# A change to a kernel

A Trainium2 kernel in raw Bass. Each change is traced through the code before it is run; then its result is given, and at the end why.

## The inputs

The reference program's inputs, by name, type and shape:

~~~text
x: float32 [64, 64, 1024]
cond_128: float32 [64, 128]
fside_S_0: float32 [64]
L0_cond_W0: float32 [128, 128]
L0_cond_b0: float32 [128]
L0_cond_W1: float32 [128, 128]
L0_cond_b1: float32 [128]
L0_cond_W2: float32 [128, 8]
L0_cond_b2: float32 [8]
L0_cond_weight: float32 [8, 64, 64, 1]
L0_cond_bias_k: float32 [8, 64]
L0_ffn_weight: float32 [1024, 1024]
L0_ffn_bias: float32 [1024]
L1_cond_weight: float32 [64, 16, 9]
L1_cond_c_weight: float32 [64, 128]
L1_ffn_W_q: int32 [1024, 1024]
L1_ffn_scale: float16 [1024, 8]
L1_ffn_zero: float16 [1024, 8]
L1_ffn_bias: float16 [1024]
~~~

## The kernel

This version passes the check below. Parts that the changes do not touch are left out, as marked.

~~~python
import concourse.bass as bass
from concourse import mybir
from contextlib import ExitStack
def adaln_ffn_kernel(nc, x, cond, fside, cw0, cb0, cw1, cb1, cw2, cb2, cwk, cbk,
                     f0w, f0b, convw, ctxw, f1q, f1s, f1z, f1b, out):
    fp32, bf16, fp16, i32 = mybir.dt.float32, mybir.dt.bfloat16, mybir.dt.float16, mybir.dt.int32
    ALU, ACT, AX = mybir.AluOpType, mybir.ActivationFunctionType, mybir.AxisListType
    B, C, L = x.shape
    P = 128
    T = B * C // P
    NB = P // C
    K = cwk.shape[0]
    D = cond.shape[1]
    CG, TAPS = convw.shape[1], convw.shape[2]
    G = C // CG
    R8 = P // CG
    S = L // R8
    PAD = TAPS // 2
    KT = L // P
    NG = f1s.shape[1]
    H = 512
# ... lines 22 to 27 stand in the diff
    ctx = ExitStack()
    with ctx:
        def sb(name, shape, dt):
            return ctx.enter_context(nc.sbuf_tensor(name, shape, dt))
# ... lines 32 to 48 stand in the diff
            return Y[:, n * L:(n + k) * L]
        def slot_dyn(t):
            return Y[:, bass.ds(t * L, L)]
        def mix_src(q, par, b):
            return ps[q][par * C:(par + 1) * C, :].rearrange("p (j t b) -> p b t j", t=T, b=NB)[:, b]
        def mix_dst(q, par, b):
            o = b * C + 16 * q + par
            return mixw[b * C:(b + 1) * C, :, o:o + 15:2]
        def held(eng, value):
            return value if isinstance(value, int) else eng.snap(value)
# ... lines 59 to 70 left out
        KF = C * C // KC
        wkf, wkr = slot(5)[:, 0:KF], slot(5)[:, KF:2 * KF]
        wkp = Y[:, 5 * L + 2 * KF:6 * L].bitcast(bf16)[:, 0:3 * KF].rearrange("p (e f) -> p e f", e=3)
        attp = Y[0:B, 6 * L:6 * L + 64].bitcast(bf16)[:, 0:KP].rearrange("p (j i k) -> p j i k", j=3, i=3)
        attr = Y[0:B, 6 * L + 64:6 * L + 64 + K]
        attpT = Y[0:KP, 6 * L + 128:6 * L + 160].bitcast(bf16)
        tapsf = slot(13).rearrange("p (o w) -> p o w", w=2 * R8)
        mlp = slot(9)
        W0_SLOT, W1_SLOT, W1C_SLOT = 20, 28, 30
        w0f = slot(W0_SLOT, 8).rearrange("p (r l) -> p r l", r=R8)
# ... lines 81 to 125 stand in the diff
        ones = work[0:1, 6400:6400 + P]
        ident_b = bias1[:, 0:P].bitcast(bf16)
        ident_h = bias1[:, P:2 * P]
# ... lines 129 to 135 stand in the diff
        zeroed = sem("zeroed")
        ident_made = sem("ident_made")
        ident_cast = sem("ident_cast")
        mlp_mm = sem("mlp_mm")
        mlp_ev = sem("mlp_ev")
# ... lines 141 to 151 left out
        rows_out = sem("rows_out")
        taps_split = sem("taps_split")
# ... lines 154 to 161 left out
        wT_ev = sem("wT_ev")
        mixed = sem("mixed")
        mixed_ev = sem("mixed_ev")
# ... lines 165 to 174 stand in the diff
        f0_done = sem("f0_done")
# ... lines 176 to 202 stand in the diff
            for i in range(3):
                sp.dma_start(wkp_d[:, i].rearrange("e k (c f) -> (k c) e f", c=KC), wkp).then_inc(wk_out, 16)
            sp.dma_start(xring[0], x_t[0]).then_inc(ld_x[0], 16)
            sp.dma_start(xring[1], x_t[1]).then_inc(ld_x[1], 16)
# ... lines 207 to 224 stand in the diff
                sp.dma_start(rowb3[:, n, :], row_bias_d[:, bass.ds(t + 4, 1), :]).then_inc(ld_rb[n], 16)
                sp.dma_start(xring[n], x_t[t + 4]).then_inc(ld_x[n], 16)
            def load_f1(row, n):
                sp.dma_start(w1i[:, n, :], f1q[bass.ds(row, P), :]).then_inc(ld_f1[n], 16)
            for t in range(12):
# ... lines 230 to 232 left out
                if t == 6:
                    sp.dma_start(zero16, f1z.rearrange("(n p) g -> p n g", p=P)).then_inc(ld["zs"], 16)
                    sp.dma_start(scale16, f1s.rearrange("(n p) g -> p n g", p=P)).then_inc(ld["zs"], 16)
                if t in (6, 8):
                    load_f1((t // 2 - 3) * P, t // 2 - 3)
            with sp.Fori(0, (KT - 2) // 2, 1) as i:
                for n in range(4):
                    next_tile(4 * i + 12 + n, n)
                    if n % 2 == 0:
                        settled()
                        sp.wait_ge(w1_cast, 2 * i + 1 + n // 2)
                        load_f1(2 * P * i + (2 + n // 2) * P, n // 2)
            for t in range(24, T - 4):
# ... lines 246 to 254 stand in the diff
                sp.dma_start(out_t[t], slot_dyn(t)).then_inc(stored, 16)
            def turn(t, n, conv_read):
                both, back = held(sp, 2 * t + 2), held(sp, 16 * t + 16)
                if conv_read is not None:
                    conv_read = held(sp, conv_read)
                sp.wait_ge(lo_done, both)
                sp.dma_start(split_d[n], split.rearrange("p r s e -> p (r s e)")).then_inc(split_out, 16)
                sp.wait_ge(split_out, back)
                if conv_read is not None:
# ... lines 264 to 299 stand in the diff
                sp.dma_start(out_t[T - 1, :, h * H:(h + 1) * H], slot(T - 1)[:, h * H:(h + 1) * H])\
                    .then_inc(stored, 16)
            sp.wait_ge(stored, 16 * (T + 1))
        @block.gpsimd
        def _(pool):
            nc.gpsimd.memset(ident[:, :], 0.0).then_inc(zeroed, 1)
            nc.gpsimd.memset(ones, 1.0).then_inc(zeroed, 1)
            pool.wait_ge(zeroed, 2)
            nc.gpsimd.affine_select(out=ident[:, :], in_=ident[:, :], compare_op=ALU.not_equal, fill=1.0, base=0,
                                    pattern=[[-1, P]], channel_multiplier=1).then_inc(ident_made, 1)
            nc.gpsimd.memset(tapsf, 0.0).then_inc(zeroed, 1)
            nc.gpsimd.memset(ones_b, 1.0).then_inc(zeroed, 1)
            pool.wait_ge(zeroed, 3)
            for r in range(R8):
                q = (r + PAD) % R8
# ... lines 315 to 320 stand in the diff
            for n in range(KT):
                if n < R8 // 2:
                    r = 2 * n
                    pool.wait_ge(w_chain, 3 * r + 3)
                    nc.gpsimd.tensor_tensor(w0c[:, r, :], w0f[:, r, :], wz[0], ALU.subtract).then_inc(w0q[0], 1)
                pool.wait_ge(w1_cast, n + 1)
                nc.gpsimd.tensor_tensor(grp(w1c[:, n, :]), grp(w1c[:, n, :]), wide(zero16[:, n, :]),
                                        ALU.subtract).then_inc(w1_step, 1)
                pool.wait_ge(w1_step, n + 1)
                nc.gpsimd.tensor_tensor(grp(w1c[:, n, :]), grp(w1c[:, n, :]), wide(scale16[:, n, :]),
# ... lines 331 to 356 stand in the diff
            nc.scalar.activation(gelu_probe, ident[:, 0:1], ACT.Gelu).then_inc(ident_cast, 1)
# ... lines 358 to 364 stand in the diff
            act.wait_ge(mlp_mm, 4)
            nc.scalar.activation(h1T, ps[2][:, 0:B], ACT.Gelu, bias=mb1).then_inc(mlp_ev, 1)
            act.wait_ge(mlp_ev, 5)
            nc.scalar.activation(ex, ps[3][0:B, 0:K], ACT.Exp, bias=nmax, accum_out=rsum).then_inc(mlp_ev, 1)
            act.wait_ge(mlp_mm, 6)
            nc.scalar.copy(attT, ps[4][0:K, 0:B]).then_inc(mlp_ev, 1)
            act.wait_ge(attp_mm, 1)
            nc.scalar.copy(attpT, ps[1][:, :].bitcast(bf16)[0:KP, 0:B]).then_inc(attp_ev, 1)
# ... lines 373 to 379 stand in the diff
                for b in range(NB):
                    ev = nc.scalar.copy(mix_dst(q, 0, b), mix_src(q, 0, b))
                ev.then_inc(mix_even, 1)
            def keep_mixed(t, m):
                for h in range(2):
                    act.wait_ge(mixed, 2 * t + h + 1)
                    nc.scalar.copy(Y[:, bass.ds((t + 2) * L + h * H, H)], ps[2 * m + h][:, :]).then_inc(mixed_ev, 1)
            def keep_turned(m, dst, dt, at):
                act.wait_ge(wT_mm, at + 1)
                pb = ps[4 + m][:, :].bitcast(dt).rearrange("p (k q) -> p k q", k=KT)
                nc.scalar.copy(dst, pb).then_inc(wT_ev, 1)
            def scale_w0(r):
                wr = Y[:, bass.ds((r + W0_SLOT) * L, L)]
                nc.scalar.activation(wr, wr, ACT.Copy, scale=w_mul).then_inc(w0v, 1)
            def cast_w1(n):
                act.wait_ge(ld_f1[n % 2], 16 * (n // 2) + 16)
                nc.scalar.copy(w1c[:, n, :], w1i[:, n % 2, :]).then_inc(w1_cast, 1)
# ... lines 397 to 403 left out
            act.wait_ge(taps_split, 4)
# ... lines 405 to 418 left out
            for n in range(KT - 1):
                if n == 2:
                    act.wait_ge(w1_cast, KT)
                keep_mixed(24 + n, n % 2)
                keep_turned(n % 4, f1T[:, :, n * P:(n + 1) * P], fp16, KT + n)
                if n == 1:
                    cast_w1(7)
# ... lines 426 to 463 stand in the diff
            yhi(T - 2, 0)
            yhi(T - 1, 1)
        def round_offset(dve, src, z, step, n0):
            nc.vector.tensor_scalar(z.bitcast(i32), src.bitcast(i32), 0x7F800000, 0x00400000,
                                    ALU.bitwise_and, ALU.bitwise_or).then_inc(step, 1)
            dve.wait_ge(step, n0 + 1)
            nc.vector.tensor_scalar(z, z, 1.5 * 2.0 ** -6, FP8_STEP, ALU.max, ALU.mult).then_inc(step, 1)
            dve.wait_ge(step, n0 + 2)
            nc.vector.tensor_tensor(src, src, z, ALU.add).then_inc(step, 1)
        def round_e4m3(dve, src, z, dst, step, n0, done):
            round_offset(dve, src, z, step, n0)
            dve.wait_ge(step, n0 + 3)
            nc.vector.tensor_tensor(dst, src, z, ALU.subtract).then_inc(done, 1)
        @block.vector
        def _(dve):
            dve.wait_ge(ld["wk"], 16)
            nc.vector.tensor_copy(wkp[:, 0, :], wkf).then_inc(wk_parts, 1)
            dve.wait_ge(wk_parts, 1)
            nc.vector.tensor_tensor(wkr, wkf, wkp[:, 0, :], ALU.subtract).then_inc(wk_parts, 1)
            dve.wait_ge(wk_parts, 2)
# ... lines 484 to 489 stand in the diff
            nc.vector.reciprocal(rinv, rsum).then_inc(mlp_ev, 1)
            dve.wait_ge(mlp_ev, 7)
            nc.vector.tensor_scalar(att, ex, rinv, None, ALU.mult).then_inc(mlp_ev, 1)
            thrice = lambda a: a.unsqueeze(1).to_broadcast([B, 3, K])
            dve.wait_ge(mlp_ev, 8)
            nc.vector.tensor_copy(attp[:, :, 0, :], thrice(att)).then_inc(att_parts, 1)
            dve.wait_ge(att_parts, 1)
            nc.vector.tensor_tensor(attr, att, attp[:, 0, 0, :], ALU.subtract).then_inc(att_parts, 1)
# ... lines 498 to 502 left out
            def scales(vmax, inv, mul, src, step, n0):
                nc.vector.tensor_scalar(vmax, src, 1e-12, None, ALU.max).then_inc(step, 1)
                dve.wait_ge(step, n0 + 1)
                nc.vector.tensor_scalar(inv, vmax, 1.0 / FP8_MAX, None, ALU.mult).then_inc(step, 1)
                dve.wait_ge(step, n0 + 2)
                nc.vector.reciprocal(mul, inv).then_inc(step, 1)
                dve.wait_ge(step, n0 + 3)
            dve.wait_ge(mlp_ev, 10)
            nc.vector.tensor_copy(mixp[:, 0, :], mixb).then_inc(bias_parts, 1)
            dve.wait_ge(bias_parts, 1)
            nc.vector.tensor_tensor(mixr, mixb, mixp[:, 0, :], ALU.subtract).then_inc(bias_parts, 1)
# ... lines 514 to 516 left out
            nc.vector.tensor_tensor(mixp[:, 2, :], mixr, mixp[:, 1, :], ALU.subtract).then_inc(bias_parts, 1)
            def largest_w0(h):
                dve.wait_ge(ld[f"f0_{h}"], 16)
                nc.vector.tensor_reduce(w_quarter[:, h:h + 1], w0f[:, 2 * h:2 * h + 2, :].rearrange("p r l -> p (r l)"),
                                        AX.X, ALU.max, apply_absolute_value=True).then_inc(w_red, 1)
# ... lines 522 to 526 left out
            def largest_mixed(t):
                dve.wait_ge(mixed_ev, 2 * t + 2)
                nc.vector.tensor_reduce(stat[:, bass.ds(t, 1)], slot_dyn(t + 2), AX.X, ALU.max,
                                        apply_absolute_value=True).then_inc(mixed_red, 1)
            dve.wait_ge(zeroed, 5)
            for q in range(4):
                place_odd(q)
            largest_w0(0)
            largest_mixed(0)
# ... lines 536 to 548 stand in the diff
            for t in range(4, 7):
                largest_mixed(t)
            largest_w0(3)
            dve.wait_ge(w_red, 4)
            nc.vector.tensor_reduce(w_part, w_quarter, AX.X, ALU.max).then_inc(w_red, 1)
# ... lines 554 to 556 left out
            nc.vector.tensor_reduce(w_all, ps[7][0:1, 0:P], AX.X, ALU.max).then_inc(w_red, 1)
            dve.wait_ge(w_pe, 2)
            scales(w_max, w_inv, w_mul, ps[7][:, 128:129], w_step, 0)
            for r in range(R8):
                if r >= 2:
                    dve.wait_ge(w0q[r % 2], r // 2)
                dve.wait_ge(w0v, r + 1)
                if r % 2:
                    round_e4m3(dve, w0f[:, r, :], wz[1], w0c[:, r, :], w_chain, 3 * r, w0q[1])
                else:
                    round_offset(dve, w0f[:, r, :], wz[0], w_chain, 3 * r)
            with dve.Fori(9, T - 1, 1) as i:
                largest_mixed(i)
            for h in range(2):
                dve.wait_ge(mixed_ev, 2 * T - 1 + h)
                nc.vector.tensor_reduce(amax_t[:, T - 1 + h:T + h], slot(T + 1)[:, h * H:(h + 1) * H], AX.X, ALU.max,
                                        apply_absolute_value=True).then_inc(mixed_red, 1)
            dve.wait_ge(mixed_red, T + 1)
            nc.vector.tensor_reduce(part_max, amax_t, AX.X, ALU.max).then_inc(mixed_red, 1)
            dve.wait_ge(x_pe, 1)
# ... lines 577 to 599 stand in the diff
                    dve.wait_ge(hi_done, 2 * t + h + 1)
                    r = slice(4 * h, 4 * h + 4)
# ... lines 602 to 654 stand in the diff
        def _(pe):
            mm = nc.tensor.matmul
# ... lines 657 to 663 stand in the diff
            mm(ps[2][:, 0:B], mw1, h0T, start=True, stop=True).then_inc(mlp_mm, 1)
            pe.wait_ge(mlp_ev, 4)
            mm(ps[3][0:B, 0:K], h1T, mw2, start=True, stop=False)
            mm(ps[3][0:B, 0:K], ones[0:1, 0:B], rowb, start=False, stop=True).then_inc(mlp_mm, 1)
            pe.wait_ge(mlp_ev, 8)
            nc.tensor.transpose(ps[4][0:K, 0:B], att, ident[0:B, 0:B]).then_inc(mlp_mm, 1)
            pe.wait_ge(ident_cast, 1)
            pe.wait_ge(att_parts, 4)
            nc.tensor.transpose(ps[1][:, :].bitcast(bf16)[0:KP, 0:B], attp.rearrange("p j i k -> p (j i k)"),
# ... lines 673 to 680 stand in the diff
                for j in range(8):
                    o2 = 8 * q + j
# ... lines 683 to 689 stand in the diff
            keep_clock(5, wkp9[:, 0:P], wkp9[:, 0:H])
            pe.wait_ge(mix_even, 4)
            pe.wait_ge(mix_odd, 4)
            pe.wait_ge(zeroed, 5)
            def mixed_products(t, n, h, first=False):
                m = n % 2
                if not first:
# ... lines 697 to 701 left out
            def mixed_bias(n, h):
                mm(ps[2 * (n % 2) + h][:, :].rearrange("p (k m) -> p k m", m=P), ones_b,
                   rowb3[:, n, :].unsqueeze(1).to_broadcast([3, H // P, P]), start=False, stop=True,
                   skip_group_check=True).then_inc(mixed, 1)
            def mixed_tile(t, n, ge, between=None):
                pe.wait_ge(ld_x[n], ge)
                pe.wait_ge(ld_rb[n], ge)
# ... lines 709 to 713 left out
            def turned(m, dt, src, idt, at, ready, ge):
                pe.wait_ge(ready, ge)
# ... lines 716 to 718 left out
                for k in range(KT):
                    last = nc.tensor.transpose(pb[:, k * P:(k + 1) * P], src(k), idt)
                last.then_inc(wT_mm, 1)
# ... lines 722 to 738 left out
            nc.tensor.transpose(ps[7][0:1, 0:P], w_part, ident[:, :]).then_inc(w_pe, 1)
            def spread_w_max():
                pe.wait_ge(w_red, 6)
                mm(ps[7][:, 128:129], ones, w_all, start=True, stop=True).then_inc(w_pe, 1)
# ... lines 743 to 753 left out
            turned1(KT - 1)
            mixed_tile(T - 1, 3, 128)
            pe.wait_ge(mixed_red, T + 2)
            pe.wait_ge(wT_ev, 2 * KT)
            nc.tensor.transpose(ps[7][0:1, 0:P], part_max, ident[:, :]).then_inc(x_pe, 1)
# ... lines 759 to 765 stand in the diff
                    if not first:
                        pe.wait_ge(x1_done, 2 * t - 1 + h)
                    for k in range(KT):
                        last = mm(ps[h][:, :], qT[n][:, k, :], f0T[:, k, h * H:(h + 1) * H],
                                  start=(k == 0), stop=(k == KT - 1))
                    last.then_inc(f0_done, 1)
            def conv(t, first=False):
# ... lines 773 to 807 stand in the diff
                step(i, 0)
                step(i + 1, 1)
            ffn1(T - 2, 0, 0)
            conv(T - 1)
            ffn1(T - 2, 0, 1)
            ffn1(T - 1, 1, 0)
            ffn1(T - 1, 1, 1)
# ... lines 815 to 831 left out
~~~

## The check

Each version is built for the chip and then run in the instruction-level simulator with its race detector on. The run must end, and the outputs must be finite and agree with the reference within bounds. A version can fail by a data race, a semaphore race, a deadlock, NaN or inf, wrong values, a read of memory that it has not written, or a refusal by the build. The simulator fills memory that was never written with NaN and refuses most reads of bytes that still belong to an earlier tile. The race detector takes semaphore waits and drains, with what follows from them, as order. Queue order serves between TensorE's matmuls and transposes, except in the row-tile case below; on another engine it does not order a compute instruction's write after an earlier compute instruction's read, whatever the distance. It also counts as data races, when nothing orders them, two engines on one PSUM bank and 32-partition quadrant, reads included; two matmuls from different row tiles of one tiling mode into one bank and quadrant; and two Pool instructions in which different Q7 cores both read or both write the same 16 partitions, the cores being counted from each operand's start partition. A wait on an engine's compute instruction covers its earlier compute instructions. Most reads of SBUF or PSUM bytes last written under another tensor's name are refused, padding included.

## Change 1, to the kernel above

~~~diff
--- before.py
+++ after.py
@@ -22,6 +22,7 @@
     BG = NB * G
     SW = S + 2
     FP8_MAX, FP8_STEP = 448.0, 2.0 ** 20
+    FP8_LEAST = 1.5 * 2.0 ** -6 * FP8_STEP
     assert (T, KT, R8, S, BG, D, L) == (32, 8, 8, 128, 8, P, 2 * H)
     x_t = x.rearrange("(t b) c l -> t (b c) l", b=NB)
     out_t = out.rearrange("(t b) c l -> t (b c) l", b=NB)
@@ -32,17 +33,16 @@
         def sem(name):
             return ctx.enter_context(nc.semaphore(name))
         row_bias_d = nc.dram_tensor("row_bias", (3, T, P), bf16, kind="Internal").ap()
-        row_ctx_d = nc.dram_tensor("row_ctx", (T, P), fp32, kind="Internal").ap()
         wkp_d = nc.dram_tensor("mixing_kernel_parts", (3, 3, K, C * C), bf16, kind="Internal").ap()
         split_d = nc.dram_tensor("split_rows", (2, P, R8 * SW * 2), fp16, kind="Internal").ap()
         Y = sb("Y", [P, (T + 2) * L], fp32)
         f0T = sb("f0T", [P, KT, L], bf16)
         f1T = sb("f1T", [P, KT, L], fp16)
         work = sb("work", [P, 7200], fp32)
-        bias0 = sb("bias0", [P, L], fp32)
+        fixed = sb("fixed", [P, L], fp32)
         bias1 = sb("bias1", [P, L], fp16)
-        taps16 = sb("taps16", [P, 2, 2, C, R8], fp16)
-        rowvec = sb("rowvec", [P, 2, P], fp32)
+        taps16 = sb("taps16", [P, 2, 2, G, R8, CG], fp16)
+        consts = sb("consts", [P, 96], fp32)
         ident = sb("ident", [P, P], fp32)
         stat = sb("stat", [P, 48], fp32)
         def slot(n, k=1):
@@ -81,45 +81,53 @@
         w1i = slot(W1_SLOT, 2).bitcast(i32).rearrange("p (n l) -> p n l", n=2)
         w1c = slot(W1C_SLOT, 4).bitcast(fp16).rearrange("p (n l) -> p n l", n=KT)
         w0c = f1T[:, :, :].bitcast(bf16)
-        wz = [bias0[:, :], slot(33)]
+        wz = [fixed[:, :], slot(33)]
         mw0, mw1 = mlp[:, 0:128], mlp[:, 128:256]
-        emb, ctw = mlp[0:B, 256:384], mlp[0:C, 384:512]
-        embT, ctwT = mlp[:, 512:576], mlp[:, 576:640]
-        h0T, h1T = mlp[:, 640:704], mlp[:, 704:768]
-        mw2 = mlp[:, 768:776]
-        att = mlp[0:B, 776:784]
-        attT = mlp[0:K, 784:848]
-        mbk = mlp[0:K, 848:912]
-        rowb = mlp[0:1, 912:920]
-        rowf = mlp[0:1, 920:984]
+        emb, ctw = mlp[0:B, 256:384], mlp[:, 384:512]
+        embT, ctwT = mlp[:, 512:576], mlp[:, 576:704]
+        h0T, h1T = mlp[:, 704:768], mlp[:, 768:832]
+        mw2 = mlp[:, 832:840]
+        att = mlp[0:B, 840:848]
+        attT = mlp[0:K, 848:912]
+        mbk = mlp[0:K, 912:976]
+        rowb = mlp[0:1, 976:984]
         mb0, mb1 = mlp[:, 984:985], mlp[:, 985:986]
         ex = mlp[0:B, 986:994]
+        fcol = mlp[:, 994:995]
         mixb = work[0:B, 7000:7064]
         mixr = work[0:B, 6936:7000]
         mixp = work[0:B, 6600:6696].bitcast(bf16).rearrange("p (e o) -> p e o", e=3)
-        mixc = work[0:B, 7064:7128]
+        convraw = work[:, 6700:6700 + CG * TAPS].rearrange("p (c k) -> p c k", c=CG)
         zs = bias1[:, 7 * P:8 * P]
         zero16, scale16 = zs[:, 0:KT * NG].rearrange("p (n g) -> p n g", g=NG), \
             zs[:, KT * NG:2 * KT * NG].rearrange("p (n g) -> p n g", g=NG)
-        qz = work[:, 0:L]
+        expo = work[:, 0:L]
         qT = [work[:, L + n * H:L + (n + 1) * H].bitcast(bf16).rearrange("p (k m) -> p k m", k=KT) for n in range(2)]
         o = 2 * L
         split = work[:, o:o + R8 * SW].bitcast(fp16).rearrange("p (r s e) -> p r s e", r=R8, e=2)
         o += R8 * SW
         convin = work[:, o:o + BG * SW].bitcast(fp16).rearrange("p (g s e) -> p g s e", g=BG, e=2)
         o += BG * SW
-        y1 = work[:, o:o + L].rearrange("p (b r m) -> p b r m", b=NB, r=R8)
+        wsum = work[:, o:o + L]
         o += L
         y1s = [work[:, o + n * L:o + (n + 1) * L].bitcast(fp16).rearrange("p (e k m) -> p e k m", e=2, k=KT)
                for n in range(2)]
+        shifted = work[0:TAPS, o:o + L]
         assert o + 2 * L <= 7200
+        ctxcol = consts[:, 0:T]
+        window = consts[:, 32:32 + 2 * R8]
+        windowp = consts[:, 48:64].bitcast(fp16).rearrange("p (e u) -> p e u", e=2)
+        tapsum = consts[:, 64:64 + TAPS]
+        tapsumT = work[0:TAPS, 6250:6250 + P]
+        ones_h = work[:, 6180:6244].bitcast(fp16)
         amax_t = stat[:, 0:T + 1]
         part_max, w_part = stat[:, 40:41], stat[:, 33:34]
         w_quarter = stat[:, 28:32]
         x_max, w_max = stat[:, 34:35], stat[:, 35:36]
         x_inv, w_inv = stat[:, 36:37], stat[:, 37:38]
         x_mul, w_mul = stat[:, 38:39], stat[:, 39:40]
-        acc_mul = stat[:, 42:43]
+        acc_neg = stat[:, 42:43]
+        x_wide = consts[:, 80:81]
         nmax, rsum, rinv = stat[0:B, 43:44], stat[0:B, 44:45], stat[0:B, 45:46]
         gelu_probe = stat[:, 41:42]
         w_all, x_all = stat[0:1, 46:47], stat[0:1, 47:48]
@@ -129,7 +137,7 @@
         ones_b = bias1[0:3, 2 * P:3 * P].bitcast(bf16)
         rowb3 = bias1[0:3, 3 * P:7 * P].bitcast(bf16).rearrange("p (n m) -> p n m", n=4)
         ps = [ctx.enter_context(nc.psum_tensor(f"ps{n}", [P, H], fp32)) for n in range(8)]
-        ld = {n: sem("ld_" + n) for n in ("mlp", "wk", "wkp", "f0_0", "f0_1", "f0_2", "f0_3", "zs", "taps", "b0", "b1")}
+        ld = {n: sem("ld_" + n) for n in ("mlp", "wk", "wkp", "f0_0", "f0_1", "f0_2", "f0_3", "zs", "taps", "b0", "b1", "convw", "window")}
         ld_f1 = [sem(f"ld_f1_{n}") for n in range(2)]
         ld_x = [sem(f"ld_x{n}") for n in range(4)]
         ld_rb = [sem(f"ld_rb{n}") for n in range(4)]
@@ -165,10 +173,20 @@
         mixed_red = sem("mixed_red")
         x_pe = sem("x_pe")
         x_step = sem("x_step")
+        ctx_done = sem("ctx_done")
+        tapsum_red = sem("tapsum_red")
+        tapsum_made = sem("tapsum_made")
+        tapsum_mm = sem("tapsum_mm")
+        window_parts = sem("window_parts")
+        wsum_mm = sem("wsum_mm")
+        wsum_ev = sem("wsum_ev")
+        shifted_mm = sem("shifted_mm")
+        shifted_ev = sem("shifted_ev")
+        fixed_mm = sem("fixed_mm")
+        fixed_step = sem("fixed_step")
         ld_x2 = [sem(f"ld_x2_{n}") for n in range(2)]
-        ld_ctx = [sem(f"ld_ctx{n}") for n in range(2)]
         pads = sem("pads")
-        xb_done = sem("xb_done")
+        wide_done = sem("wide_done")
         v_done = sem("v_done")
         q_step = sem("q_step")
         q_done = sem("q_done")
@@ -176,27 +194,25 @@
         x1_done = sem("x1_done")
         hi_done = sem("hi_done")
         lo_done = sem("lo_done")
-        x1b_done = sem("x1b_done")
         split_out = sem("split_out")
         split_in = sem("split_in")
         conv_done = sem("conv_done")
-        y1_done = sem("y1_done")
         yhi_done = sem("yhi_done")
         ylo_done = sem("ylo_done")
+        seeded = sem("seeded")
         f1_done = sem("f1_done")
         res_done = sem("res_done")
         stored = sem("stored")
         block = ctx.enter_context(nc.Block())
-        N_MLP = 11
         @block.sync
         def _(sp):
             col = lambda a: a.rearrange("(p a) -> p a", a=1)
             row = lambda a: a.rearrange("(a n) -> a n", a=1)
             sp.dma_start(wkf, cwk.rearrange("k (c o) i a -> (k c) (o i a)", c=KC)).then_inc(ld["wk"], 16)
             for dst, src in ((emb, cond), (mw0, cw0), (mb0, col(cb0)), (mw1, cw1), (mb1, col(cb1)), (mw2, cw2),
-                             (rowb, row(cb2)), (mbk, cbk), (ctw, ctxw), (rowf, row(fside))):
+                             (rowb, row(cb2)), (mbk, cbk), (ctw[0:C, :], ctxw), (ctw[C:P, :], ctxw)):
                 sp.dma_start(dst, src).then_inc(ld["mlp"], 16)
-            f0_rows = f0w.rearrange("(s r) l -> s r l", r=R8)
+            f0_rows = f0w.rearrange("(r s) l -> s r l", r=R8)
             def load_f0(h):
                 sp.dma_start(w0f[:, 2 * h:2 * h + 2, :], f0_rows[:, 2 * h:2 * h + 2, :]).then_inc(ld[f"f0_{h}"], 16)
             sp.wait_ge(wk_parts, 4)
@@ -207,18 +223,16 @@
             sp.wait_ge(wk_out, 48)
             sp.dma_start(wkp9, wkp_d.rearrange("j i k f -> (j i k) f")).then_inc(ld["wkp"], 16)
             load_f0(0)
-            sp.wait_ge(mlp_ev, N_MLP)
             sp.wait_ge(bias_parts, 4)
             sp.dma_start(row_bias_d.rearrange("e t (b o) -> (t b) e o", b=NB), mixp).then_inc(rows_out, 16)
-            sp.dma_start(row_ctx_d.rearrange("t (b o) -> (t b) o", b=NB), mixc).then_inc(rows_out, 16)
             sp.dma_start(xring[2], x_t[2]).then_inc(ld_x[2], 16)
             sp.dma_start(xring[3], x_t[3]).then_inc(ld_x[3], 16)
-            sp.wait_ge(rows_out, 32)
+            sp.wait_ge(rows_out, 16)
             for n in range(4):
                 sp.dma_start(rowb3[:, n, :], row_bias_d[:, n, :]).then_inc(ld_rb[n], 16)
             load_f0(1)
             def settled():
-                sp.wait_ge(rows_out, 32)
+                sp.wait_ge(rows_out, 16)
             def next_tile(t, n):
                 settled()
                 sp.wait_ge(mixed, 2 * t + 2)
@@ -246,9 +260,6 @@
                 next_tile(t, t % 4)
             def load_x(t, n):
                 sp.dma_start(slot_dyn(t), x_t[t]).then_inc(ld_x2[n], 16)
-            def load_ctx(t, n):
-                sp.dma_start(rowvec[:, n, :], row_ctx_d[bass.ds(t, 1), :].to_broadcast([P, P]))\
-                    .then_inc(ld_ctx[n], 16)
             def store(t):
                 settled()
                 sp.wait_ge(res_done, 2 * t + 2)
@@ -264,36 +275,37 @@
                     sp.wait_ge(conv_done, conv_read)
                 sp.dma_start(convin.rearrange("p g s e -> p g (s e)"),
                              split_d[n].rearrange("(g c) (r f) -> (c r) g f", g=BG, r=R8)).then_inc(split_in, 16)
-            load_ctx(0, 0)
-            load_ctx(1, 1)
+            win_src = f0b.rearrange("(s r) -> s r", r=R8)
+            sp.wait_ge(zeroed, 6)
+            sp.dma_start(window[:, PAD:PAD + R8], win_src).then_inc(ld["window"], 16)
+            sp.dma_start(window[1:P, 0:PAD], win_src[0:P - 1, R8 - PAD:R8]).then_inc(ld["window"], 16)
+            sp.dma_start(window[0:P - 1, PAD + R8:], win_src[1:P, 0:PAD]).then_inc(ld["window"], 16)
             sp.wait_ge(w0q[0], R8 // 2)
-            sp.dma_start(bias0[:, :], row(f0b).to_broadcast([P, L])).then_inc(ld["b0"], 16)
+            sp.dma_start(fixed[:, :], row(f0b).to_broadcast([P, L])).then_inc(ld["b0"], 16)
             sp.wait_ge(mixed, 2 * T)
-            load_x(0, 0)
-            load_x(1, 1)
+            for t in range(2):
+                load_x(t, t)
             sp.wait_ge(w1d, KT)
             sp.dma_start(bias1[:, :], row(f1b).to_broadcast([P, L])).then_inc(ld["b1"], 16)
-            for t in range(2):
+            def next_x(t, n):
+                settled()
                 sp.wait_ge(q_done, t + 1)
-                sp.wait_ge(xb_done, t + 1)
-                load_x(t + 2, t)
-                turn(t, t, 2 * t if t else None)
+                load_x(t + 2, n)
+            for t in range(3):
+                turn(t, t % 2, 2 * t if t else None)
+                next_x(t, t % 2)
             def phase2(t, n, more):
+                store(t - 3)
+                turn(t, n, 2 * t)
                 if more:
-                    settled()
-                    sp.wait_ge(q_done, t + 1)
-                    sp.wait_ge(xb_done, t + 1)
-                    load_x(t + 2, n)
-                settled()
-                sp.wait_ge(y1_done, 2 * t - 2)
-                load_ctx(t, n)
-                turn(t, n, 2 * t)
-                store(t - 2)
-            with sp.Fori(2, T - 2 - 1, 2) as i:
+                    next_x(t, n)
+            with sp.Fori(3, T - 2 - 1, 2) as i:
                 for n in range(2):
-                    phase2(i + n, n, True)
+                    phase2(i + n, 1 - n, True)
+            phase2(T - 3, 1, True)
             for n in range(2):
                 phase2(T - 2 + n, n, False)
+            store(T - 3)
             store(T - 2)
             for h in range(2):
                 sp.wait_ge(res_done, 2 * T - 1 + h)
@@ -315,6 +327,8 @@
                 pool.dma_start(tapsf[r::R8, :, R8 - 1 - q:R8 - 1 - q + TAPS],
                                convw.rearrange("o c k -> c o k")).then_inc(ld["taps"], 16)
             nc.gpsimd.memset(mixw, 0.0).then_inc(zeroed, 1)
+            nc.gpsimd.memset(window, 0.0).then_inc(zeroed, 1)
+            nc.gpsimd.memset(ones_h, 1.0).then_inc(zeroed, 1)
             grp = lambda a: a.rearrange("p (g k) -> p g k", g=NG)
             wide = lambda a: a.unsqueeze(2).to_broadcast([P, NG, L // NG])
             pool.wait_ge(ld["zs"], 32)
@@ -331,26 +345,11 @@
                                         ALU.mult).then_inc(w1d, 1)
             pool.wait_ge(x_step, 4)
             nc.gpsimd.memset(split, 0.0).then_inc(pads, 1)
-            def add_bias0(t, n, ge):
-                pool.wait_ge(ld["b0"], 16)
-                pool.wait_ge(ld_x2[n], ge)
-                nc.gpsimd.tensor_tensor(slot_dyn(t), slot_dyn(t), bias0[:, :], ALU.add).then_inc(xb_done, 1)
-            def add_bias1(t):
-                parts = held(pool, 2 * t + 2)
-                pool.wait_ge(ld["b1"], 16)
-                pool.wait_ge(lo_done, parts)
-                nc.gpsimd.tensor_tensor(slot_dyn(t), slot_dyn(t), bias1[:, :], ALU.add).then_inc(x1b_done, 1)
-            add_bias0(0, 0, 16)
-            add_bias0(1, 1, 16)
-            with pool.Fori(0, T - 2 - 1, 2) as i:
-                add_bias1(i)
-                add_bias0(i + 2, 0, 8 * i + 32)
-                add_bias1(i + 1)
-                add_bias0(i + 3, 1, 8 * i + 32)
-            add_bias1(T - 2)
-            add_bias1(T - 1)
         @block.scalar
         def _(act):
+            for b in range(NB):
+                act.dma_start(convraw[b * C:(b + 1) * C], convw).then_inc(ld["convw"], 16)
+                act.dma_start(fcol[b * C:(b + 1) * C, :], fside.rearrange("(p a) -> p a", a=1)).then_inc(ld["convw"], 16)
             act.wait_ge(ident_made, 1)
             nc.scalar.copy(ident_b, ident[:, :]).then_inc(ident_cast, 1)
             nc.scalar.copy(ident_h, ident[:, :]).then_inc(ident_cast, 1)
@@ -358,7 +357,7 @@
             act.wait_ge(mlp_mm, 1)
             nc.scalar.copy(embT, ps[0][:, 0:B]).then_inc(mlp_ev, 1)
             act.wait_ge(mlp_mm, 2)
-            nc.scalar.copy(ctwT, ps[7][:, 0:C]).then_inc(mlp_ev, 1)
+            nc.scalar.copy(ctwT, ps[7][:, 0:P]).then_inc(mlp_ev, 1)
             act.wait_ge(ld["mlp"], 160)
             act.wait_ge(mlp_mm, 3)
             nc.scalar.activation(h0T, ps[1][:, 0:B], ACT.Gelu, bias=mb0).then_inc(mlp_ev, 1)
@@ -373,7 +372,13 @@
             act.wait_ge(mlp_mm, 7)
             nc.scalar.copy(mixb, ps[5][0:B, 0:C]).then_inc(mlp_ev, 1)
             act.wait_ge(mlp_mm, 8)
-            nc.scalar.copy(mixc, ps[6][0:B, 0:C]).then_inc(mlp_ev, 1)
+            act.wait_ge(ld["convw"], 64)
+            for b in range(NB):
+                r = slice(b * C, (b + 1) * C)
+                nc.scalar.activation(ctxcol[r, :], ps[6][r, 0:B].rearrange("p (t b) -> p b t", b=NB)[:, b],
+                                     ACT.Identity, bias=fcol[r, :]).then_inc(ctx_done, 1)
+            act.wait_ge(tapsum_mm, 1)
+            nc.scalar.copy(tapsumT, ps[4][0:TAPS, 0:P]).then_inc(tapsum_made, 1)
             act.wait_ge(zeroed, 5)
             for q in range(4):
                 act.wait_ge(mix_mm, q + 1)
@@ -426,38 +431,44 @@
             keep_turned(3, f1T[:, :, 7 * P:8 * P], fp16, 2 * KT - 1)
             keep_mixed(T - 1, 1)
             def scaled(t):
+                act.wait_ge(q_done, t)
+                nc.scalar.activation(expo, slot_dyn(t + 2), ACT.Copy, scale=x_wide).then_inc(wide_done, 1)
                 nc.scalar.activation(slot_dyn(t + 2), slot_dyn(t + 2), ACT.Copy, scale=x_mul).then_inc(v_done, 1)
             def hi(t):
                 v = slot_dyn(t).rearrange("p (s r) -> p r s", r=R8)
-                act.wait_ge(pads, 1)
+                both = held(act, 2 * t + 2)
+                act.wait_ge(x1_done, both)
                 for h in range(2):
-                    act.wait_ge(x1_done, 2 * t + h + 1)
                     if h == 0:
                         act.wait_ge(split_out, 16 * t)
                     r = slice(4 * h, 4 * h + 4)
-                    s0 = h
-                    nc.scalar.copy(split[:, r, s0:s0 + S, 0], v[:, r, :]).then_inc(hi_done, 1)
+                    nc.scalar.copy(split[:, r, h:h + S, 0], v[:, r, :]).then_inc(hi_done, 1)
             def yhi(t, n):
                 for b in range(NB):
-                    act.wait_ge(y1_done, 2 * t + b + 1)
-                    nc.scalar.copy(y1s[n][:, 0, :, b * C:(b + 1) * C], y1[:, b, :, :]).then_inc(yhi_done, 1)
+                    act.wait_ge(conv_done, 2 * t + b + 1)
+                    nc.scalar.copy(y1s[n][:, 0, :, b * C:(b + 1) * C].rearrange("p r (g a) -> p g r a", g=G),
+                                   ps[4 + b][:, :].rearrange("p (g r a) -> p g r a", g=G, r=R8)).then_inc(yhi_done, 1)
+            def keep_sums(h):
+                act.wait_ge(wsum_mm, h + 1)
+                nc.scalar.copy(wsum[:, h * H:(h + 1) * H], ps[6 + h][:, :]).then_inc(wsum_ev, 1)
+                act.wait_ge(shifted_mm, h + 1)
+                nc.scalar.copy(shifted[:, h * H:(h + 1) * H], ps[2 + h][0:TAPS, :]).then_inc(shifted_ev, 1)
             act.wait_ge(x_step, 3)
+            nc.scalar.activation(slot(2), slot(2), ACT.Copy, scale=x_mul).then_inc(v_done, 1)
             scaled(1)
+            act.wait_ge(pads, 1)
+            hi(0)
+            keep_sums(0)
             scaled(2)
-            act.wait_ge(pads, 1)
-            v0 = slot(0).rearrange("p (s r) -> p r s", r=R8)
-            for h in range(2):
-                act.wait_ge(x1_done, h + 1)
-                r = slice(4 * h, 4 * h + 4)
-                nc.scalar.copy(split[:, r, h:h + S, 0], v0[:, r, :]).then_inc(hi_done, 1)
             hi(1)
+            keep_sums(1)
             yhi(0, 0)
+            scaled(3)
             with act.Fori(2, T - 2 - 1, 2) as i:
                 for n in range(2):
-                    scaled(i + n + 1)
                     hi(i + n)
                     yhi(i + n - 1, 1 - n)
-            scaled(T - 1)
+                    scaled(i + n + 2)
             hi(T - 2)
             yhi(T - 3, 1)
             hi(T - 1)
@@ -484,6 +495,8 @@
             nc.vector.tensor_copy(wkp[:, 1, :], wkr).then_inc(wk_parts, 1)
             dve.wait_ge(wk_parts, 3)
             nc.vector.tensor_tensor(wkp[:, 2, :], wkr, wkp[:, 1, :], ALU.subtract).then_inc(wk_parts, 1)
+            dve.wait_ge(ld["convw"], 64)
+            nc.vector.tensor_reduce(tapsum, convraw.rearrange("p c k -> p k c"), AX.X, ALU.add).then_inc(tapsum_red, 1)
             dve.wait_ge(mlp_mm, 5)
             nc.vector.tensor_reduce(nmax, ps[3][0:B, 0:K], AX.X, ALU.max, negate=True).then_inc(mlp_ev, 1)
             dve.wait_ge(mlp_ev, 6)
@@ -536,13 +549,17 @@
             largest_mixed(1)
             largest_w0(1)
             dve.wait_ge(ld["taps"], 16 * R8)
-            tv = tapsf.rearrange("p o (h r) -> p h o r", h=2)
+            tv = tapsf.rearrange("p (g a) (h r) -> p h g r a", g=G, h=2)
             for h in range(2):
-                nc.vector.tensor_copy(taps16[:, 0, h, :, :], tv[:, h]).then_inc(taps_split, 1)
+                nc.vector.tensor_copy(taps16[:, 0, h], tv[:, h]).then_inc(taps_split, 1)
             dve.wait_ge(taps_split, 2)
             for h in range(2):
-                nc.vector.tensor_tensor(taps16[:, 1, h, :, :], tv[:, h], taps16[:, 0, h, :, :], ALU.subtract)\
+                nc.vector.tensor_tensor(taps16[:, 1, h], tv[:, h], taps16[:, 0, h], ALU.subtract)\
                     .then_inc(taps_split, 1)
+            dve.wait_ge(ld["window"], 48)
+            nc.vector.tensor_copy(windowp[:, 0], window).then_inc(window_parts, 1)
+            dve.wait_ge(window_parts, 1)
+            nc.vector.tensor_tensor(windowp[:, 1], window, windowp[:, 0], ALU.subtract).then_inc(window_parts, 1)
             largest_mixed(2)
             largest_mixed(3)
             largest_w0(2)
@@ -577,23 +594,29 @@
             nc.vector.tensor_reduce(x_all, ps[7][0:1, 0:P], AX.X, ALU.max).then_inc(mixed_red, 1)
             dve.wait_ge(x_pe, 2)
             scales(x_max, x_inv, x_mul, ps[7][:, 128:129], x_step, 0)
-            nc.vector.tensor_tensor(acc_mul, x_inv, w_inv, ALU.mult).then_inc(x_step, 1)
-            nc.vector.tensor_scalar(slot(2), slot(2), x_mul, None, ALU.mult).then_inc(x_step, 1)
-            dve.wait_ge(x_step, 5)
+            nc.vector.tensor_scalar(x_wide, x_mul, FP8_STEP, None, ALU.mult).then_inc(x_step, 1)
+            nc.vector.tensor_scalar(acc_neg, x_inv, w_inv, -1.0, ALU.mult, ALU.mult).then_inc(x_step, 1)
+            dve.wait_ge(x_step, 4)
+            nc.vector.tensor_scalar(expo, slot(2), x_wide, None, ALU.mult).then_inc(wide_done, 1)
+            def offset(t):
+                dve.wait_ge(wide_done, t + 1)
+                nc.vector.tensor_scalar(expo.bitcast(i32), expo.bitcast(i32), 0x7F800000, 0x00400000,
+                                        ALU.bitwise_and, ALU.bitwise_or).then_inc(q_step, 1)
+                dve.wait_ge(q_step, 2 * t + 1)
+                dve.wait_ge(v_done, t + 1)
+                nc.vector.scalar_tensor_tensor(out=slot_dyn(t + 2), in0=expo, scalar=FP8_LEAST, in1=slot_dyn(t + 2),
+                                               op0=ALU.max, op1=ALU.add).then_inc(q_step, 1)
             def quantise(t, n):
-                if not (isinstance(t, int) and t == 0):
-                    dve.wait_ge(q_done, t)
-                    dve.wait_ge(v_done, t)
-                round_e4m3(dve, slot_dyn(t + 2), qz, qT[n].rearrange("p k m -> p (k m)"), q_step, 3 * t, q_done)
-            def residual0(t):
-                v = slot_dyn(t).rearrange("p (s r) -> p r s", r=R8)
-                dve.wait_ge(xb_done, t + 1)
+                dve.wait_ge(q_step, 2 * t + 2)
+                nc.vector.scalar_tensor_tensor(out=qT[n].rearrange("p k m -> p (k m)"), in0=expo, scalar=FP8_LEAST,
+                                               in1=slot_dyn(t + 2), op0=ALU.max, op1=ALU.subtract).then_inc(q_done, 1)
+            def residual0(t, n, ge):
+                dve.wait_ge(ld_x2[n], ge)
                 for h in range(2):
                     dve.wait_ge(f0_done, 2 * t + h + 1)
-                    r = slice(4 * h, 4 * h + 4)
-                    nc.vector.scalar_tensor_tensor(out=v[:, r, :], in0=ps[h][:, :].rearrange("p (r s) -> p r s", r=4),
-                                                   scalar=acc_mul, in1=v[:, r, :], op0=ALU.mult, op1=ALU.add)\
-                        .then_inc(x1_done, 1)
+                    v = Y[:, bass.ds(t * L + h * H, H)]
+                    nc.vector.scalar_tensor_tensor(out=v, in0=ps[h][:, :], scalar=acc_neg, in1=v, op0=ALU.mult,
+                                                   op1=ALU.add).then_inc(x1_done, 1)
             def lo(t):
                 v = slot_dyn(t).rearrange("p (s r) -> p r s", r=R8)
                 for h in range(2):
@@ -602,53 +625,80 @@
                     s = slice(h, h + S)
                     nc.vector.tensor_tensor(split[:, r, s, 1], v[:, r, :], split[:, r, s, 0], ALU.subtract)\
                         .then_inc(lo_done, 1)
-            def add_ctx(t, n, ge, first=False):
-                dve.wait_ge(ld_ctx[n], ge)
-                for b in range(NB):
-                    dve.wait_ge(conv_done, 2 * t + b + 1)
-                    if not first:
-                        dve.wait_ge(yhi_done, 2 * t - 1 + b)
-                        dve.wait_ge(ylo_done, 2 * t - 1 + b)
-                    nc.vector.tensor_tensor(y1[:, b, :, :], ps[4 + b][:, :].rearrange("p (m r) -> p r m", r=R8),
-                                            rowvec[:, n, b * C:(b + 1) * C].unsqueeze(1).to_broadcast([P, R8, C]),
-                                            ALU.add).then_inc(y1_done, 1)
             def ylo(t, n):
                 for b in range(NB):
                     dve.wait_ge(yhi_done, 2 * t + b + 1)
-                    nc.vector.tensor_tensor(y1s[n][:, 1, :, b * C:(b + 1) * C], y1[:, b, :, :],
-                                            y1s[n][:, 0, :, b * C:(b + 1) * C], ALU.subtract).then_inc(ylo_done, 1)
+                    part = lambda e: y1s[n][:, e, :, b * C:(b + 1) * C].rearrange("p r (g a) -> p g r a", g=G)
+                    nc.vector.tensor_tensor(part(1), ps[4 + b][:, :].rearrange("p (g r a) -> p g r a", g=G, r=R8),
+                                            part(0), ALU.subtract).then_inc(ylo_done, 1)
             def residual1(t, h):
-                dve.wait_ge(x1b_done, t + 1)
                 dve.wait_ge(f1_done, 2 * t + h + 1)
                 v = Y[:, bass.ds(t * L + h * H, H)]
                 nc.vector.tensor_tensor(v, ps[2 + h][:, :], v, ALU.add).then_inc(res_done, 1)
+            def seed(t, h):
+                c = slice(h * H, (h + 1) * H)
+                nc.vector.scalar_tensor_tensor(out=ps[2 + h][:, :], in0=wsum[:, c], scalar=ctxcol[:, bass.ds(t, 1)],
+                                               in1=fixed[:, c], op0=ALU.mult, op1=ALU.add).then_inc(seeded, 1)
+            def fixed_part(h):
+                c = slice(h * H, (h + 1) * H)
+                dve.wait_ge(fixed_mm, h + 1)
+                nc.vector.tensor_tensor(fixed[:, c], ps[2 + h][:, :], fixed[:, c], ALU.add).then_inc(fixed_step, 1)
+            offset(0)
             quantise(0, 0)
+            offset(1)
+            residual0(0, 0, 16)
             quantise(1, 1)
-            residual0(0)
             lo(0)
+            offset(2)
+            residual0(1, 1, 16)
             quantise(2, 0)
-            residual0(1)
             lo(1)
-            add_ctx(0, 0, 16, True)
+            dve.wait_ge(ld["b0"], 16)
+            dve.wait_ge(ld["b1"], 16)
+            for h in range(2):
+                fixed_part(h)
+            for h in range(2):
+                c = slice(h * H, (h + 1) * H)
+                dve.wait_ge(fixed_step, h + 1)
+                nc.vector.tensor_tensor(fixed[:, c], fixed[:, c], bias1[:, c], ALU.add).then_inc(fixed_step, 1)
+            dve.wait_ge(fixed_step, 4)
+            dve.wait_ge(wsum_ev, 2)
+            dve.wait_ge(ctx_done, 2)
+            for h in range(2):
+                seed(0, h)
             ylo(0, 0)
-            def step(t, n, ctx_ge, more=True):
-                residual0(t)
-                lo(t)
+            offset(3)
+            residual0(2, 0, 32)
+            quantise(3, 1)
+            lo(2)
+            residual1(0, 0)
+            seed(1, 0)
+            ylo(1, 1)
+            def step(t, n, ge, more=True):
+                residual1(t - 3, 1)
+                seed(t - 2, 1)
+                if more:
+                    offset(t + 1)
+                residual0(t, n, ge)
                 if more:
                     quantise(t + 1, 1 - n)
+                lo(t)
                 residual1(t - 2, 0)
-                add_ctx(t - 1, 1 - n, ctx_ge)
+                seed(t - 1, 0)
                 ylo(t - 1, 1 - n)
-                residual1(t - 2, 1)
-            with dve.Fori(2, T - 2 - 1, 2) as i:
-                step(i, 0, 8 * i)
-                step(i + 1, 1, 8 * i + 16)
-            step(T - 2, 0, 8 * (T - 2))
-            step(T - 1, 1, 8 * (T - 2) + 16, False)
+            with dve.Fori(3, T - 2 - 1, 2) as i:
+                step(i, 1, 8 * i + 8)
+                step(i + 1, 0, 8 * i + 24)
+            step(T - 3, 1, 8 * T - 16)
+            step(T - 2, 0, 8 * T)
+            step(T - 1, 1, 8 * T, False)
+            residual1(T - 3, 1)
+            seed(T - 2, 1)
             residual1(T - 2, 0)
-            add_ctx(T - 1, 1, 8 * T)
+            seed(T - 1, 0)
             ylo(T - 1, 1)
             residual1(T - 2, 1)
+            seed(T - 1, 1)
             residual1(T - 1, 0)
             residual1(T - 1, 1)
         @block.tensor
@@ -657,7 +707,7 @@
             pe.wait_ge(ident_made, 1)
             pe.wait_ge(ld["mlp"], 160)
             nc.tensor.transpose(ps[0][:, 0:B], emb, ident[0:B, 0:B]).then_inc(mlp_mm, 1)
-            nc.tensor.transpose(ps[7][:, 0:C], ctw, ident[0:C, 0:C]).then_inc(mlp_mm, 1)
+            nc.tensor.transpose(ps[7][:, 0:P], ctw, ident[:, :]).then_inc(mlp_mm, 1)
             pe.wait_ge(mlp_ev, 1)
             mm(ps[1][:, 0:B], mw0, embT, start=True, stop=True).then_inc(mlp_mm, 1)
             pe.wait_ge(mlp_ev, 3)
@@ -673,8 +723,9 @@
                                 ident_b[0:B, 0:B]).then_inc(attp_mm, 1)
             pe.wait_ge(mlp_ev, 9)
             mm(ps[5][0:B, 0:C], attT, mbk, start=True, stop=True).then_inc(mlp_mm, 1)
-            mm(ps[6][0:B, 0:C], embT, ctwT, start=True, stop=False)
-            mm(ps[6][0:B, 0:C], ones[0:1, 0:B], rowf, start=False, stop=True).then_inc(mlp_mm, 1)
+            mm(ps[6][:, 0:B], ctwT, embT, start=True, stop=True).then_inc(mlp_mm, 1)
+            pe.wait_ge(tapsum_red, 1)
+            nc.tensor.transpose(ps[4][0:TAPS, 0:P], tapsum, ident[:, :]).then_inc(tapsum_mm, 1)
             pe.wait_ge(ld["wkp"], 16)
             pe.wait_ge(attp_ev, 1)
             for q in range(4):
@@ -683,7 +734,7 @@
                     last = mm(ps[q][:, j * B:(j + 1) * B], wkp9[:, o2 * 2 * C:(o2 + 1) * 2 * C],
                               attpT, start=True, stop=True)
                 last.then_inc(mix_mm, 1)
-            pe.wait_ge(mlp_ev, N_MLP)
+            pe.wait_ge(ctx_done, 2)
             def keep_clock(count, lhsT, rhs):
                 for _ in range(count):
                     mm(ps[6][:, :], lhsT, rhs, start=True, stop=True)
@@ -759,7 +810,8 @@
             pe.wait_ge(mixed_red, T + 3)
             mm(ps[7][:, 128:129], ones, x_all, start=True, stop=True).then_inc(x_pe, 1)
             pe.wait_ge(taps_split, 4)
-            keep_clock(18, f0T[:, 0, 0:P], f0T[:, 0, 0:H])
+            pe.wait_ge(window_parts, 2)
+            pe.wait_ge(zeroed, 7)
             def ffn0(t, n, first=False):
                 pe.wait_ge(q_done, t + 1)
                 for h in range(2):
@@ -773,35 +825,47 @@
                 pe.wait_ge(split_in, 16 * t + 16)
                 for b in range(NB):
                     if not first:
-                        pe.wait_ge(y1_done, 2 * t - 1 + b)
+                        pe.wait_ge(ylo_done, 2 * t - 1 + b)
                     for g in range(G):
                         parts = [(xp, wp, h) for xp, wp in ((0, 0), (0, 1), (1, 0)) for h in range(2)]
                         for j, (xp, wp, h) in enumerate(parts):
                             last = mm(ps[4 + b][:, g * P:(g + 1) * P], convin[:, b * G + g, h:h + S, xp],
-                                      taps16[:, wp, h, g * CG:(g + 1) * CG, :].rearrange("p a b -> p (a b)"),
+                                      taps16[:, wp, h, g].rearrange("p r a -> p (r a)"),
                                       start=(j == 0), stop=(j == len(parts) - 1))
                     last.then_inc(conv_done, 1)
-            def ffn1(t, n, h, first=False):
+            def ffn1(t, n, h):
                 pe.wait_ge(ylo_done, 2 * t + 2)
-                if not first:
-                    pe.wait_ge(res_done, 2 * t - 1 + h)
+                pe.wait_ge(seeded, 2 * t + 1 + h)
                 for e in range(2):
                     for k in range(KT):
                         last = mm(ps[2 + h][:, :], y1s[n][:, e, k, :], f1T[:, k, h * H:(h + 1) * H],
+                                  start=False, stop=(e == 1 and k == KT - 1), skip_group_check=True)
+                last.then_inc(f1_done, 1)
+            def weight_sums(h):
+                c = slice(h * H, (h + 1) * H)
+                for k in range(KT):
+                    last = mm(ps[6 + h][:, :], ones_h, f1T[:, k, c], start=(k == 0), stop=(k == KT - 1))
+                last.then_inc(wsum_mm, 1)
+                for e in range(2):
+                    for k in range(KT):
+                        last = mm(ps[2 + h][0:TAPS, :], windowp[:, e, R8 - 1 - k:R8 - 1 - k + TAPS], f1T[:, k, c],
                                   start=(e == 0 and k == 0), stop=(e == 1 and k == KT - 1))
-                last.then_inc(f1_done, 1)
+                last.then_inc(shifted_mm, 1)
             ffn0(0, 0, True)
+            weight_sums(0)
             ffn0(1, 1)
-            keep_clock(8, f0T[:, 0, 0:P], f0T[:, 0, 0:H])
+            weight_sums(1)
+            for h in range(2):
+                pe.wait_ge(shifted_ev, h + 1)
+                mm(ps[2 + h][:, :], tapsumT, shifted[:, h * H:(h + 1) * H], start=True, stop=True).then_inc(fixed_mm, 1)
             ffn0(2, 0)
             conv(0, True)
-            keep_clock(10, f0T[:, 0, 0:P], f0T[:, 0, 0:H])
             def step(t, n, first=False):
                 if not first:
                     ffn0(t, n)
-                ffn1(t - 2, n, 0, first)
+                ffn1(t - 2, n, 0)
                 conv(t - 1)
-                ffn1(t - 2, n, 1, first)
+                ffn1(t - 2, n, 1)
             step(2, 0, True)
             step(3, 1)
             with pe.Fori(4, T - 1, 2) as i:
~~~

### Trace

1. Hunks in order.
- Constants: `FP8_LEAST`.
- Buffers: `row_ctx_d`, `rowvec` and `bias0` go. `fixed`, `consts` [P,96] and a re-laid `taps16` arrive. New views of `work` are `convraw`, `expo`, `wsum`, `shifted`, `tapsumT` and `ones_h`.
- Semaphores: `ctx_done`, `tapsum_*`, `window_parts`, `wsum_*`, `shifted_*`, `fixed_*`, `wide_done`, `seeded`, `ld["convw"]` and `ld["window"]` are added; `ld_ctx`, `xb_done`, `x1b_done` and `y1_done` go.
- SP: natural row order for f0, three `window` DMAs, new phase 2 order.
- Pool: two memsets are added and the bias adds go.
- ACT: `convraw`/`fcol` loads, `ctxcol`, `tapsumT`, `scaled`, `hi`, `yhi`, `keep_sums`.
- DVE: `tapsum`, window split, `offset`/`quantise`, `fixed_part`, `seed`, step order.
- PE: `tapsum` transpose, `weight_sums`, seeded `ffn1`.

2. Sizes: `KT=8`, `T=32`, `R8=8` and `CG=16`. `BG=8` with `T=32` gives `B=64`, `C=64`, `NB=2`, `G=4`. The right pad `window[0:P-1, PAD+R8:]` has 8-PAD columns against PAD in the source, so PAD=4 and TAPS=9. In `work`, `split` is 2048:3088, `convin` 3088:4128, `wsum` 4128:5152, `y1s[0]` 5152:6176 and `y1s[1]` 6176:7200. `ones_h` 6180:6244, `tapsumT` 6250:6378, `ones` 6400:6528, `mixp` 6600:6696, `convraw` 6700:6844 and `mixr` 6936:7000 do not overlap. The placement of `xring` and `mixw` is left out.

3. Are the early counts right? `ld["mlp"]` receives ten DMAs, which is 160. `mlp_ev` now stops at 10, and no printed wait asks for 11. `zeroed` goes ident 1, `ones` 2, `tapsf` 3, `ones_b` 4, `mixw` 5, `window` 6, `ones_h` 7. `ld["convw"]` receives four DMAs, which is 64. These close.

4. Is the folded bias algebra right? The taps land at column `R8 - 1 - q + k`, so a conv column is the output position reversed. Column k therefore stands for l = 8s+7-k, and `windowp[:, e, R8-1-k:...]` reads b0 at l+j-PAD. The highest column is 7+8=15, inside 16. `tapsumT` times `shifted` then gives the projection of conv(b0), and `fixed` adds both biases. The algebra closes.

5. Do the seeded banks accumulate? `fixed_mm` writes all 512 columns of `ps[2 + h]` with `start=True`, so the written-bits are set. The Trainium skill's PSUM page says VectorE writes leave the bits alone, and that a matmul without `first_mm` adds where they are set. Later `ffn1` matmuls all use `start=False`. This closes.

6. When do the three `window` DMAs issue? DVE has, between `largest_mixed(1)` and `largest_mixed(2)`: `dve.wait_ge(ld["window"], 48)`. SP issues those DMAs after the definition of `turn`, hence after `for t in range(24, T - 4): next_tile(t, t % 4)`. The last trip is t=27, and `next_tile` holds `sp.wait_ge(mixed, 2 * t + 2)`, which is 56. So SP reaches the window only after PE has finished mixed tile 27.

7. Can PE finish tile 27 while DVE stands at that wait? Everything after it in DVE's program is unissued: `largest_w0(2)`, `largest_w0(3)`, `w_part`, `w_all`, `scales(w_max, ...)` and the eight roundings for `w0c`. So `w_red` stays at 2, because only `largest_w0(0)` and `largest_w0(1)` have run, and `w_chain` stays 0. Pool's even rows wait `w_chain, 3 * r + 3`, so no row of `w0c` is finished.

8. What does ACT need for tiles near 27? Its printed loop runs `keep_mixed(24 + n, ...)`, then `keep_turned(n % 4, f1T..., fp16, KT + n)`. At n=0, `keep_turned` waits `wT_mm` at KT+1 = 9. The f1 turns take `at` 8 to 15, so the first eight turns are those of f0, whose source is `w0c`. With `w0c` unwritten, `wT_mm` cannot reach 9 and ACT cannot reach `keep_mixed(25)`.

9. Does PE need `keep_mixed(25)` before tile 27? Tile 27 uses m=1, banks `ps[2]` and `ps[3]`, as does tile 25, and `if not first:` opens the guard on reuse. The wait itself is left out, but without it PE would overwrite a bank ACT still has to read. PE is also blocked in its own order: `spread_w_max` waits `w_red, 6`, and the f0 turns wait for their sources. The call sites are left out, but the f0 turns must precede the f1 turns that ACT pairs with tiles 24 onward.

10. The cycle: DVE waits for the window DMAs; SP waits for `mixed` 56; PE waits for ACT's evacuation and the f0 turns; those wait for `w0c`; `w0c` waits for DVE's code after the window wait. `taps_split` 4 is incremented before the stuck wait, but it opens nothing further on. Pool's memset of `window` does not help, since SP has not reached the DMAs.

11. Phase 2, for a later fault. ACT, after `act.wait_ge(x_step, 3)`, scales `slot(2)` in place. DVE reads `slot(2)` into `expo` after `x_step` 4. Does anything hold the ACT write behind that read? No `wide_done` wait precedes the ACT instruction, and `offset(0)` orders only later DVE work through `v_done`. This is a data race on `slot(2)`. For t≥1 both products run on ACT, with `expo` guarded by `q_done`. No printed wait orders the in-place scale after the `expo` read there, but both instructions only read the old value before the write on that engine's FIFO; the check does not credit that queue order for a write after a read, so this may be a second exposure.

12. Remaining places. `ylo` reads `ps[4 + b]` after `yhi_done`, and conv reuses the bank after `ylo_done` 2t-1+b. `yhi` waits for a conv issued after the `ffn1` that last read its `y1s`. Seeds follow `residual1` of the previous tile and half. The quantised value is negated, and `acc_neg` carries the -1. All close.

13. Ranking: the `slot(2)` race lies after the global maximum, which needs all 32 mixed tiles. The stall of steps 6 to 10 comes before that, on every schedule, since SP, DVE and ACT are each held in program order. The run should stop there, with the race never reached.

Verdict before the run: it deadlocks (chance of passing: 3 in 100).

### Result

The version deadlocked.

~~~text
DeadlockException: Deadlock detected!
simulate(): machine quiescent with 35 timeline(s) still parked — deadlock:
  core 0 I-130: parked on SemWait { wait: SyncWait { sync_type: semaphore, id: 151, ant_name: Some("mixed"), wait_mode: sem_ge_imm, wait_value: Some(22), wait_reg: None }, receive_overhead_ns: 0 }
  core 0 I-1694: parked on SemWait { wait: SyncWait { sync_type: semaphore, id: 141, ant_name: Some("w_red"), wait_mode: sem_ge_imm, wait_value: Some(5), wait_reg: None }, receive_overhead_ns: 29 }
  core 0 I-466: parked on SemWait { wait: SyncWait { sync_type: semaphore, id: 142, ant_name: Some("w_chain"), wait_mode: sem_ge_imm, wait_value: Some(3), wait_reg: None }, receive_overhead_ns: 35 }
[cut]
~~~

## Trying a fix

Steps 6 to 10 found this cycle, though SP stops sooner: `mixed` 22 is its `next_tile(10, ...)`, `w_red` 5 likely PE's transpose of `w_part`, `w_chain` 3 Pool's row 0. Moving DVE's window split past the `largest_mixed` loop frees all; waits for step 11's races are added.

~~~diff
--- before.py
+++ after.py
@@ -434,4 +434,5 @@
                 act.wait_ge(q_done, t)
                 nc.scalar.activation(expo, slot_dyn(t + 2), ACT.Copy, scale=x_wide).then_inc(wide_done, 1)
+                act.wait_ge(wide_done, t + 1)
                 nc.scalar.activation(slot_dyn(t + 2), slot_dyn(t + 2), ACT.Copy, scale=x_mul).then_inc(v_done, 1)
             def hi(t):
@@ -455,4 +456,5 @@
                 nc.scalar.copy(shifted[:, h * H:(h + 1) * H], ps[2 + h][0:TAPS, :]).then_inc(shifted_ev, 1)
             act.wait_ge(x_step, 3)
+            act.wait_ge(wide_done, 1)
             nc.scalar.activation(slot(2), slot(2), ACT.Copy, scale=x_mul).then_inc(v_done, 1)
             scaled(1)
@@ -557,8 +559,4 @@
                 nc.vector.tensor_tensor(taps16[:, 1, h], tv[:, h], taps16[:, 0, h], ALU.subtract)\
                     .then_inc(taps_split, 1)
-            dve.wait_ge(ld["window"], 48)
-            nc.vector.tensor_copy(windowp[:, 0], window).then_inc(window_parts, 1)
-            dve.wait_ge(window_parts, 1)
-            nc.vector.tensor_tensor(windowp[:, 1], window, windowp[:, 0], ALU.subtract).then_inc(window_parts, 1)
             largest_mixed(2)
             largest_mixed(3)
@@ -585,4 +583,8 @@
             with dve.Fori(9, T - 1, 1) as i:
                 largest_mixed(i)
+            dve.wait_ge(ld["window"], 48)
+            nc.vector.tensor_copy(windowp[:, 0], window).then_inc(window_parts, 1)
+            dve.wait_ge(window_parts, 1)
+            nc.vector.tensor_tensor(windowp[:, 1], window, windowp[:, 0], ALU.subtract).then_inc(window_parts, 1)
             for h in range(2):
                 dve.wait_ge(mixed_ev, 2 * T - 1 + h)
@@ -636,4 +638,5 @@
                 v = Y[:, bass.ds(t * L + h * H, H)]
                 nc.vector.tensor_tensor(v, ps[2 + h][:, :], v, ALU.add).then_inc(res_done, 1)
+                dve.wait_ge(res_done, 2 * t + h + 1)
             def seed(t, h):
                 c = slice(h * H, (h + 1) * H)
~~~

SP's window DMAs need `mixed` 56 and `zeroed` 6, neither of which depends on the moved DVE lines, and PE takes `window_parts` 2 only later. The `wide_done` waits hold each in-place scale behind the read for `expo`; the `res_done` wait holds `seed` behind `residual1` on its bank. Each count is reached by an instruction already issued. What remains is risk from left-out placements in `work`, extra wait registers in the loops, or a fault in phase 2 never yet run. Chance of passing: 73 in 100.

The patched version passed the check.

The run confirms that the stall is gone and that the patched version reports no race; it was not run on a chip. It cures the deadlock. No run tested the three added waits alone. "Each count is reached by an instruction already issued": ACT's wait for `wide_done` 1 counts DVE's write of `expo`, possibly not yet issued. The window split gives up its early place; SP could perhaps issue the DMAs before its tile loops instead; that was not run.

## Why change 1 failed

The rule comes from the code: each engine issues in program order, so a wait must not stand ahead of work that its own increment needs. Before the change DVE had no window wait here; the DMAs behind its `ld["taps"]` wait are issued by Pool, ahead of Pool's waits on other engines. A chip would hang too: the Trainium skill's page on debugging hangs lists an unsatisfiable set of semaphore waits as a usual cause.

The trace in hindsight. The forecast of a deadlock was right; steps 6 and 7 decided it. Step 10, "SP waits for `mixed` 56": SP is parked at 22, very likely because PE stops on `w_red` 5, not at ACT's evacuation near tile 25.

Step 12, "All close": `seed(t, h)` overwrites the bank that `residual1(t - 1, h)` reads, with only DVE queue order between them. Before the change DVE only read that bank, and PE waited for `res_done` before writing it. The patched version adds `dve.wait_ge(res_done, 2 * t + h + 1)` at the end of `residual1`. No run showed that fault, nor the `slot(2)` race of step 11. Step 11's "second exposure" inside `scaled` now has a `wide_done` wait as well.

Steps 8 and 9 rested on left-out guards and call sites. TAPS=9 in step 2 does not follow from PAD=4, which also allows 8; the input list's `L1_cond_weight` [64, 16, 9] gives it. Step 2's "`BG=8` with `T=32` gives `B=64`, `C=64`" does not follow, since `BG = NB * G` is `P / CG` whatever `C` is; the 64-column views `embT` and `mixb` give the two values.

To carry over. When a change adds a DMA and a wait on it, find the point in the issuing queue where the DMA stands, and check that nothing before it needs, directly or through other engines, work placed after the new wait on the waiting engine.
